# A change to a kernel

A Trainium2 kernel in raw Bass for eight cores. Each change is traced through the code before it is run; then its result is given, and at the end why.

## The inputs

From the reference program:

~~~python
kernel_name = 'mk_metaformer_d1_conv_nhwc512_r4_8652d1'
~~~

The reference program's inputs, by name, type and shape, before any split over the cores:

~~~text
x: float32 [32, 56, 56, 128]
L0_conv_w1: float32 [1, 1, 128, 64]
L0_conv_g1: float32 [64]
L0_conv_b1: float32 [64]
L0_conv_m1: float32 [64]
L0_conv_v1: float32 [64]
L0_conv_w2: float32 [3, 3, 2, 64]
L0_conv_g2: float32 [64]
L0_conv_b2: float32 [64]
L0_conv_m2: float32 [64]
L0_conv_v2: float32 [64]
L0_conv_w3: float32 [1, 1, 64, 128]
L0_conv_g3: float32 [128]
L0_conv_b3: float32 [128]
L0_conv_m3: float32 [128]
L0_conv_v3: float32 [128]
L0_ffn_Wa: float32 [3, 40, 40]
L0_ffn_ba: float32 [3, 40]
L0_ffn_Ws: float32 [3, 40, 40]
L0_ffn_bs: float32 [3, 40]
~~~

## The kernel

This version passes the check below. Parts that the changes do not touch are left out, as marked.

~~~python
from contextlib import ExitStack
import numpy as np
import concourse.bass as bass
from concourse import mybir
F32 = mybir.dt.float32
BF16 = mybir.dt.bfloat16
ALU = mybir.AluOpType
ACT = mybir.ActivationFunctionType
AX_X = mybir.AxisListType.X
P = 128
CORES = 8
BATCH_ALL, HEIGHT, WIDTH, C = 32, 56, 56, 128
BATCH = BATCH_ALL // CORES
CM = 64
HALF = CM // 2
PAIRS = BATCH // 2
NJ, NQ = 7, 8
NPAIR = (NJ + 1) // 2
NK, NO = 4, 2
RING = HEIGHT // (NK * NO)
GROUPS = PAIRS * RING
NT = NJ * P
NH = NT // NO
WPAD = 2
WROW = NJ * NQ * 2
WSLOT = WPAD + WROW
WLEN = RING * NK * WSLOT + 2 * WPAD
WIN_ROWS = (1, 2, 0, 3)
GE = 40
UNITS = 3
U0 = GE + 1
U1 = GE + 2
FW = 32
FB = UNITS * FW
NB = 3
NOUT = 6
YROWS = 32
YSTEP = 11
NIBBLE = 16
BN_EPS = 0.001
LN1_EPS, LN2_EPS = 1e-6, 1e-5
ROUND = float(2 ** 23)
BIG = float(2 ** 100)
F_NIB, F_HI, F_MID, F_LO, F_ONE, F_OFF = 0, 9, 15, 19, 21, 24
BEHIND = 5
ACT_TILES, ACT_FIRST, FIRST = 3, 2, 5
BASE_TILES, LAST_TILES, LAST = 1, 5, 4
LAST_FREE = 3
WARM = 6
KEEP_WARM = 5
STEPS = GROUPS + 12
FILLED, DRAINS = 6, 14
N_VAR = 1
N_LN = N_VAR + 4
N_RS = 3
N_FEAT = 17
F_READ = 5
N_POST = 10
K_ID, K_W16, K_IOTA, K_EPS, K_NHALF, K_PART = 0, 128, 176, 192, 206, 207
K_END = K_PART + 3
E_BN = K_END
E_W1 = E_BN + 4 * 4
EARLY = E_W1 + CM
# ... lines 64 to 68 left out
LATE = L_L2 + (2 * NB - 1) * YROWS
def build(nc, x, early, late, out):
    ctx = ExitStack()
    with ctx:
        def sb(name, shape, dt=F32):
            return ctx.enter_context(nc.sbuf_tensor(name, shape, dt))
        def sem(name):
            return ctx.enter_context(nc.semaphore(name))
# ... lines 77 to 84 left out
        l1_sb = late_sb[0:UNITS * U0, L_L1:L_L2].rearrange("p (s n) -> p s n", s=2)
        l2_sb = late_sb[0:UNITS * U1, L_L2:LATE].rearrange("p (b n) -> p b n", n=YROWS)
        warm = sb("warm", [P, 1])
        bn_scale = sb("bn_scale", [P, 4])
# ... lines 89 to 107 left out
        o_sb = sb("o_sb", [P, RING, NJ, C])
        feat = sb("feat", [P, RING, NB * FB], BF16)
        picks = sb("picks", [P, RING, NJ, 2])
        stats = sb("stats", [P, RING, 2, 2 * NPAIR, 3])
# ... lines 112 to 127 left out
        notadd = sb("notadd", [P, NJ])
        ft_sb = sb("ft_sb", [FB, 2, NB * P], BF16)
        h0_sb = sb("h0_sb", [UNITS * U0, 3, 4 * P])
        h1_sb = sb("h1_sb", [UNITS * U1, 5 * P])
        yt_sb = sb("yt_sb", [NB * YROWS, P])
        both = sb("both", [P, NJ, 3, 2])
        ysel = sb("ysel", [P, NJ, 3])
        yclip = sb("yclip", [P, NJ, 3])
        active = sb("active", [P, NJ])
        yround = sb("yround", [P, NJ, 2])
        target = sb("target", [P, NJ, 2])
        hot = sb("hot", [P, NJ, 2, NIBBLE])
        pt = ctx.enter_context(nc.psum_tensor("pt", [P, 1024], F32))
        p3 = ctx.enter_context(nc.psum_tensor("p3", [P, 1024], F32))
        p1 = ctx.enter_context(nc.psum_tensor("p1", [P, 512], F32))
        p2 = ctx.enter_context(nc.psum_tensor("p2", [P, 512], F32))
        ph0 = ctx.enter_context(nc.psum_tensor("ph0", [P, 512], F32))
        pm = ctx.enter_context(nc.psum_tensor("pm", [P, 512], F32))
        ph1 = pm
        pyt = p1[0:NB * YROWS, 0:P]
        py = pt[:, NT:NT + NB * YROWS]
        early_loaded = sem("early_loaded")
        late_loaded = sem("late_loaded")
        warm_ready = sem("warm_ready")
        x_loaded = [sem(f"x_loaded{v}") for v in range(RING)]
        rows_copied = [sem(f"rows_copied{v}") for v in range(RING)]
        out_stored = [sem(f"out_stored{v}") for v in range(RING)]
        bn_folded = sem("bn_folded")
        bn3_psum = sem("bn3_psum")
        setup_steps = sem("setup_steps")
        rings_cleared = sem("rings_cleared")
        stats1_taken = sem("stats1_taken")
        stats2_taken = sem("stats2_taken")
        ln_steps = sem("ln_steps")
        std_ready = sem("std_ready")
# ... lines 163 to 166 left out
        c1_psum = sem("c1_psum")
        win_ready = sem("win_ready")
        c2_psum = sem("c2_psum")
        h2_ready = sem("h2_ready")
        c3_psum = sem("c3_psum")
        x1_steps = sem("x1_steps")
        feat_steps = sem("feat_steps")
        ft_psum = sem("ft_psum")
# ... lines 175 to 178 left out
        h1_ready = sem("h1_ready")
        yt_psum = sem("yt_psum")
        yt_ready = sem("yt_ready")
        y_psum = sem("y_psum")
        base_ready = sem("base_ready")
# ... lines 184 to 187 left out
        CONV3_SETUP = BN3_DIAG + 1 + 2 * NO
        N_SETUP = CONV3_SETUP + 9 + UNITS + 2
        N_BN = 5
        N_CLEARED = 7
        BN_SCALE1, BN_SCALE2, BN_SCALE3 = 0, 2, 3
        def at(g, count, stage, *part):
            if 0 <= g < count:
                stage(g, *part)
        def base_tiles(g):
            return LAST_TILES if g >= GROUPS - LAST else BASE_TILES
        def act_tiles(g):
            return ACT_FIRST if 1 <= g < FIRST else ACT_TILES
        def feature_rows(g):
            return (p2 if g >= GROUPS - LAST_FREE else ph0)[0:FB, 0:NB * P // 2].bitcast(BF16)
        def layer0_bank(g, c):
            return p3[:, 512:1024] if c == 1 and g >= GROUPS - LAST_FREE else ph0
        with nc.Block() as block:
            @block.sync
            def _(sp):
                def load(g):
                    pair, v = divmod(g, RING)
                    if g >= RING:
                        sp.wait_ge(x1_steps, 2 * (g - RING + 1))
                    if g == 2:
                        sp.dma_start(late_sb[:], late).then_inc(late_loaded, 16)
                    sp.dma_start(x_sb[:, v].rearrange("p j c -> p (j c)"), x[g]).then_inc(x_loaded[v], 16)
                def copy_rows(g):
                    pair, v = divmod(g, RING)
                    sp.wait_ge(win_ready, 2 * g + 2)
                    k = NK * v
                    n = NK - 1 if v == RING - 1 else NK
                    sp.dma_start(win[CM:CM + HALF, :, WSLOT * (k + 1):WSLOT * (k + 1 + n)],
                                 win[HALF:CM, :, WSLOT * k:WSLOT * (k + n)]).then_inc(rows_copied[v], 16)
                    n = 1 if v == 0 else 0
                    sp.dma_start(win[CM + HALF:P, :, WSLOT * (k - 1 + n):WSLOT * (k + NK - 1)],
                                 win[0:HALF, :, WSLOT * (k + n):WSLOT * (k + NK)]).then_inc(rows_copied[v], 16)
                def store(g):
                    pair, v = divmod(g, RING)
                    sp.wait_ge(post_steps, N_POST * (g + 1))
                    sp.dma_start(out[g], o_sb[:, v].rearrange("p j c -> p (j c)")).then_inc(out_stored[v], 16)
                for step in range(STEPS):
                    if step < FILLED:
                        at(step, GROUPS, load)
                        at(step - 4, GROUPS, copy_rows)
                    elif step < DRAINS:
                        at(step, GROUPS, load)
                        at(step - 4, GROUPS, copy_rows)
                        at(step - 11, GROUPS, store)
                    else:
                        at(step - 4, GROUPS, copy_rows)
                        at(step - 11, GROUPS, store)
                for v in range(RING):
                    sp.wait_ge(out_stored[v], 16 * PAIRS)
            @block.tensor
            def _(pe):
                def warm_up(_):
                    for n in range(WARM):
                        nc.tensor.matmul(pm[:].rearrange("p (n c) -> p n c", c=P), ones[:], ones[:, None, :].to_broadcast([P, 4, P]),
                                         start=True, stop=True)
                def keep_warm(_):
                    nc.tensor.matmul(pm[:, 0:2 * P].rearrange("p (n c) -> p n c", c=P), ones[:], ones[:, None, :].to_broadcast([P, 2, P]),
                                     start=True, stop=True)
# ... lines 250 to 252 left out
                def spread_conv3(_):
                    pe.wait_ge(setup_steps, BN3_DIAG)
                    nc.tensor.matmul(p3[:, 0:2 * C], ones[:], diag[:], start=True, stop=True).then_inc(bn3_psum, 1)
                def transpose(g):
                    v = g % RING
                    pe.wait_ge(z_ready, g + 1)
                    pe.wait_ge(z_act_ready, g + 1)
                    if g >= 1:
                        pe.wait_ge(zt_ready, g)
                    shown = g - 8
                    if shown >= 0:
                        pe.wait_ge(post_steps, N_POST * shown + 1)
                    for j in range(NJ):
                        last = nc.tensor.transpose(pt[:, P * j:P * j + P], z_sb[:, v, j], ident)
                    last.then_inc(zt_psum, 1)
                def conv1(g):
                    v = g % RING
                    pe.wait_ge(zt_ready, g + 1)
                    if g >= 1:
                        pe.wait_ge(win_ready, 2 * g)
                    shown = min(g - 7, GROUPS - 1)
                    if shown >= 0:
                        pe.wait_ge(yt_ready, shown + 1)
                    for h in range(2):
                        for o in range(NO):
                            b = NO * h + o
                            last = nc.tensor.matmul(p1[32 * b:32 * b + 32, 0:NH].rearrange("p (j a) -> p j a", j=NJ),
                                                    w1_sb[:, HALF * h:HALF * h + HALF], zt_sb[:, v, :, 64 * o:64 * o + 64],
                                                    start=True, stop=True)
                    last.then_inc(c1_psum, 1)
                def conv2(g, dx):
                    pair, v = divmod(g, RING)
                    if dx == 0:
                        if g == 0:
                            pe.wait_ge(late_loaded, 16)
                        pe.wait_ge(win_ready, 2 * g + 2)
                        if v == 0:
                            pe.wait_ge(rows_copied[v], 32 * (pair + 1))
# ... lines 291 to 296 left out
                        rows = win[:, h, first:first + NK * WSLOT].rearrange("p (k a) -> p k a", a=WSLOT)[:, :, 0:WROW]
                        for o in range(NO):
                            b = NO * o + h
                            last = nc.tensor.matmul(p2[32 * b:32 * b + 32, 0:NH].rearrange("p (k a) -> p k a", k=NK),
                                                    v2_sb[:, h, dx + 1, HALF * o:HALF * o + HALF], rows,
                                                    start=(dx == 0), stop=(dx == -1))
                    if dx == -1:
                        last.then_inc(c2_psum, 1)
                def conv3(g):
                    v = g % RING
                    pe.wait_ge(h2_ready, 2 * (g + 1))
                    if g == 0:
                        pe.wait_ge(setup_steps, CONV3_SETUP)
                    if g >= 1:
                        pe.wait_ge(x1_steps, 2 * g - 1)
                    for j in range(NJ):
                        for o in range(NO):
                            last = nc.tensor.matmul(p3[CM * o:CM * o + CM, P * j:P * j + P], h2_sb[:, j, o], w3_sb[:, o],
                                                    start=True, stop=True)
                    last.then_inc(c3_psum, 1)
                def features(g):
                    v = g % RING
                    pe.wait_ge(feat_steps, N_FEAT * (g + 1))
                    if g == 0:
                        pe.wait_ge(setup_steps, N_SETUP)
                    if g >= GROUPS - LAST_FREE:
                        pe.wait_ge(h2_ready, 2 * GROUPS)
                        pe.wait_ge(ft_ready, g)
                    elif g >= 1:
                        pe.wait_ge(h0_ready, 3 * g)
                    for b in range(NB):
                        last = nc.tensor.transpose(feature_rows(g)[:, P * b:P * b + P], feat[:, v, FB * b:FB * b + FB], ident_bf[:])
                    last.then_inc(ft_psum, 1)
                def cols(c):
                    return (0, 2 * P) if c < 2 else (2 * P, P)
                def layer0(g, c):
                    v = g % RING
                    if c == 0:
                        pe.wait_ge(ft_ready, g + 1)
                    if c > 0 and g >= GROUPS - LAST_FREE:
                        if c == 1:
                            pe.wait_ge(x1_steps, 2 * GROUPS - 1)
                        else:
                            pe.wait_ge(h0_ready, 3 * g + 1)
                    elif c > 0 or g >= 1:
                        pe.wait_ge(h0_ready, 3 * g + c)
                    lo, n = cols(c)
                    for p in range(2):
                        last = nc.tensor.matmul(layer0_bank(g, c)[0:UNITS * U0, n * p:n * p + n], l0_sb[:, c, p], ft_sb[:, g % 2, lo:lo + n],
                                                start=True, stop=True)
                    last.then_inc(h0_psum, 1)
                def layer1(g, c):
                    if c == 0 and g >= 1:
                        pe.wait_ge(h1_ready, 2 * g)
                    if c == 2:
                        pe.wait_ge(h1_ready, 2 * g + 1)
                    pe.wait_ge(h0_ready, 3 * g + c + 1)
                    lo, n = cols(c)
                    first = 2 * P if c == 1 else 0
                    for p in range(2):
                        last = nc.tensor.matmul(ph1[0:UNITS * U1, first:first + n], l1_sb[:, p], h0_sb[:, c, n * p:n * p + n],
                                                start=(p == 0), stop=(p == 1))
                    last.then_inc(h1_psum, 1)
                def layer2(g):
                    v = g % RING
                    pe.wait_ge(h1_ready, 2 * g + 2)
                    if g >= 1:
                        pe.wait_ge(yt_ready, g)
                    newest = min(g + 6, GROUPS - 1)
                    if newest >= 0:
                        pe.wait_ge(win_ready, 2 * (newest + 1))
                    for c, b in ((0, 0), (0, 1), (2, 2), (1, 0), (1, 1)):
                        w = l2_sb[:, 2 * b + (c if b < 2 else 0)]
                        last = nc.tensor.matmul(pyt[YROWS * b:YROWS * (b + 1)], w, h1_sb[:, 2 * P * c + P * (b % 2):2 * P * c + P * (b % 2) + P],
                                                start=(c != 1), stop=(c != 0), skip_group_check=True)
                    last.then_inc(yt_psum, 1)
                def outputs(g):
                    v = g % RING
                    pe.wait_ge(yt_ready, g + 1)
                    if g >= 1:
                        pe.wait_ge(post_steps, N_POST * (g - 1) + 1)
                    t = min(g + 7, GROUPS - 1)
                    if t >= 0:
                        pe.wait_ge(zt_ready, t + 1)
                    nc.tensor.transpose(py, yt_sb[:], ident[0:NB * YROWS, 0:NB * YROWS]).then_inc(y_psum, 1)
                for step in range(STEPS):
                    if step < FILLED:
                        at(step - 2, GROUPS, transpose)
                        at(step - 5, GROUPS, conv2, 0)
                        at(step - 5, GROUPS, conv2, 1)
                        at(step - 3, 1, spread_conv3)
                        at(step - 5, GROUPS, conv2, -1)
                        at(step - 2, KEEP_WARM, keep_warm)
                        at(step - 2, GROUPS, conv1)
                        at(step - 5, GROUPS, conv3)
                    elif step < DRAINS:
                        at(step - 5, GROUPS, conv2, 0)
                        at(step - 8, GROUPS, features)
                        at(step - 9, GROUPS, layer1, 2)
                        at(step - 10, GROUPS, outputs)
                        at(step - 5, GROUPS, conv2, 1)
                        at(step - 8, GROUPS, layer0, 0)
                        at(step - 5, GROUPS, conv2, -1)
                        at(step - 2, GROUPS, transpose)
                        at(step - 8, GROUPS, layer1, 0)
                        at(step - 8, GROUPS, layer0, 1)
                        at(step - 9, GROUPS, layer2)
                        at(step - 2, KEEP_WARM, keep_warm)
                        at(step - 5, GROUPS, conv3)
                        at(step - 2, GROUPS, conv1)
                        at(step - 8, GROUPS, layer0, 2)
                        at(step - 8, GROUPS, layer1, 1)
                    else:
                        at(step - 8, GROUPS, features)
                        at(step - 5, GROUPS, conv2, 0)
                        at(step - 10, GROUPS, outputs)
                        at(step - 9, GROUPS, layer1, 2)
                        at(step - 8, GROUPS, layer0, 0)
                        at(step - 5, GROUPS, conv2, 1)
                        at(step - 2, GROUPS, transpose)
                        at(step - 5, GROUPS, conv2, -1)
                        at(step - 8, GROUPS, layer0, 1)
                        at(step - 9, GROUPS, layer2)
                        at(step - 8, GROUPS, layer1, 0)
                        at(step - 5, GROUPS, conv3)
                        at(step - 2, GROUPS, conv1)
                        at(step - 8, GROUPS, layer0, 2)
                        at(step - 8, GROUPS, layer1, 1)
            @block.scalar
            def _(act):
                act.dma_start(early_sb[:], early).then_inc(early_loaded, 16)
                act.wait_ge(warm_ready, 1)
                nc.scalar.activation(warm[:], warm[:], ACT.Sqrt)
                def zt_out(g):
                    v = g % RING
                    act.wait_ge(zt_psum, g + 1)
                    if g >= RING:
                        act.wait_ge(c1_psum, g - RING + 1)
                    nc.scalar.copy(zt_sb[:, v].rearrange("p j t -> p (j t)"), pt[:, 0:NT]).then_inc(zt_ready, 1)
                def win_out(g, h):
                    v = g % RING
                    if h == 0:
# ... lines 439 to 445 left out
                    dst = win[0:CM, h, WSLOT * NK * v:WSLOT * NK * (v + 1)].rearrange("p (k a) -> p k a", a=WSLOT)[:, :, WPAD:]
                    nc.scalar.activation(dst, p1[block, 0:NH].rearrange("p (a k) -> p k a", k=NK), ACT.Relu,
                                         scale=bn_scale[block, BN_SCALE1 + h:BN_SCALE1 + h + 1],
                                         bias=bn_bias[block, BN_SCALE1 + h:BN_SCALE1 + h + 1]).then_inc(win_ready, 1)
                def h2_out(g):
                    v = g % RING
                    act.wait_ge(c2_psum, g + 1)
                    if g >= 1:
                        act.wait_ge(c3_psum, g)
                    for o in range(NO):
                        rows = slice(CM * o, CM * o + CM)
                        nc.scalar.activation(h2_sb[rows, :, o].rearrange("p j (a k) -> p j a k", k=NK),
                                             p2[rows, 0:NH].rearrange("p (k j a) -> p j a k", k=NK, j=NJ), ACT.Relu,
                                             scale=bn_scale[rows, BN_SCALE2:BN_SCALE2 + 1],
                                             bias=bn_bias[rows, BN_SCALE2:BN_SCALE2 + 1]).then_inc(h2_ready, 1)
                def normalise_act(g, part):
                    v = g % RING
                    if part == 0:
                        act.wait_ge(rs_steps, N_RS * (g + 1))
                        if g >= RING:
                            act.wait_ge(x1_steps, 2 * (g - RING + 1))
                    for j in range(1) if part == 0 else range(1, act_tiles(g)):
                        last = nc.scalar.activation(z_sb[:, v, j], x_sb[:, v, j], ACT.Identity,
                                                    scale=rs_sb[:, v, 0, j:j + 1], bias=rs_sb[:, v, 1, j:j + 1])
                    if part == 1:
                        last.then_inc(z_act_ready, 1)
                def base_act(g, part):
                    v = g % RING
                    w = (v + BEHIND) % RING
                    if part == 0:
                        act.wait_ge(rs_steps, N_RS * (g + BEHIND + 1))
                        act.wait_ge(feat_steps, N_FEAT * g + F_READ)
                    half = (base_tiles(g) + 1) // 2
                    for j in range(half) if part == 0 else range(half, base_tiles(g)):
                        nc.scalar.activation(o_sb[:, v, j], o_sb[:, v, j], ACT.Identity,
                                             scale=rs_sb[:, w, 2, NJ + j:NJ + j + 1],
                                             bias=rs_sb[:, w, 1, NJ + j:NJ + j + 1]).then_inc(base_act_ready, 1)
                def ft_out(g):
                    v = g % RING
                    act.wait_ge(ft_psum, g + 1)
                    if g >= 2:
                        act.wait_ge(h0_psum, 3 * (g - 1))
                    nc.scalar.copy(ft_sb[:, g % 2], feature_rows(g)).then_inc(ft_ready, 1)
                def h0_out(g, c):
                    v = g % RING
                    n = 4 * P if c < 2 else 2 * P
                    act.wait_ge(h0_psum, 3 * g + c + 1)
                    if g >= 1:
                        act.wait_ge(h1_psum, 3 * (g - 1) + c + 1)
                    nc.scalar.activation(h0_sb[:, c, 0:n], layer0_bank(g, c)[0:UNITS * U0, 0:n], ACT.Relu).then_inc(h0_ready, 1)
                def h1_out(g, part):
                    lo, n = ((0, 4 * P), (4 * P, P))[part]
                    act.wait_ge(h1_psum, 3 * g + 2 + part)
                    if g >= 1:
                        act.wait_ge(yt_psum, g)
                    nc.scalar.activation(h1_sb[:, lo:lo + n], ph1[0:UNITS * U1, 0:n], ACT.Relu).then_inc(h1_ready, 1)
                def yt_out(g):
                    v = g % RING
                    act.wait_ge(yt_psum, g + 1)
                    if g >= 1:
                        act.wait_ge(y_psum, g)
                    nc.scalar.copy(yt_sb[:], pyt).then_inc(yt_ready, 1)
                def roots(n):
                    w = n % RING
                    act.wait_ge(ln_steps, N_LN * n + N_VAR)
                    nc.scalar.activation(std[:], veps[:, w], ACT.Sqrt).then_inc(std_ready, 1)
                for step in range(STEPS):
                    if step < FILLED:
                        at(step - 2, GROUPS, normalise_act, 0)
                        at(step - 2, GROUPS, normalise_act, 1)
                        at(step - 1, GROUPS + BEHIND, roots)
                        at(step - 3, GROUPS, win_out, 0)
                        at(step - 3, GROUPS, win_out, 1)
                        at(step - 2, GROUPS, zt_out)
                        at(step - 5, GROUPS, h2_out)
                    elif step < DRAINS:
                        at(step - 2, GROUPS, normalise_act, 0)
                        at(step - 9, GROUPS, h1_out, 0)
                        at(step - 2, GROUPS, normalise_act, 1)
                        at(step - 8, GROUPS, ft_out)
                        at(step - 3, GROUPS, win_out, 0)
                        at(step - 9, GROUPS, h1_out, 1)
                        at(step - 3, GROUPS, win_out, 1)
                        at(step - 8, GROUPS, h0_out, 0)
                        at(step - 5, GROUPS, h2_out)
                        at(step - 8, GROUPS, base_act, 0)
                        at(step - 8, GROUPS, base_act, 1)
                        at(step - 2, GROUPS, zt_out)
                        at(step - 1, GROUPS + BEHIND, roots)
                        at(step - 9, GROUPS, yt_out)
                        at(step - 8, GROUPS, h0_out, 1)
                        at(step - 8, GROUPS, h0_out, 2)
                    else:
                        at(step - 3, GROUPS, win_out, 0)
                        at(step - 8, GROUPS, base_act, 0)
                        at(step - 8, GROUPS, base_act, 1)
                        at(step - 9, GROUPS, h1_out, 0)
                        at(step - 8, GROUPS, ft_out)
                        at(step - 2, GROUPS, normalise_act, 0)
                        at(step - 2, GROUPS, normalise_act, 1)
                        at(step - 9, GROUPS, h1_out, 1)
                        at(step - 8, GROUPS, h0_out, 0)
                        at(step - 3, GROUPS, win_out, 1)
                        at(step - 5, GROUPS, h2_out)
                        at(step - 2, GROUPS, zt_out)
                        at(step - 1, GROUPS + BEHIND, roots)
                        at(step - 8, GROUPS, h0_out, 1)
                        at(step - 9, GROUPS, yt_out)
                        at(step - 8, GROUPS, h0_out, 2)
            @block.gpsimd
            def _(pool):
                nc.gpsimd.memset(ones[:], 1.0).then_inc(rings_cleared, 1)
                pads = win[:, :, WSLOT:-WSLOT - 2 * WPAD].rearrange("p h (k a) -> p h k a", a=WSLOT)[:, :, :, 0:WPAD]
                nc.gpsimd.memset(pads, 0.0).then_inc(rings_cleared, 1)
                nc.gpsimd.memset(win[:, :, 0:WSLOT], 0.0).then_inc(rings_cleared, 1)
                nc.gpsimd.memset(win[:, :, -WSLOT - 2 * WPAD:], 0.0).then_inc(rings_cleared, 1)
                nc.gpsimd.memset(feat[:], 0.0).then_inc(rings_cleared, 1)
                nc.gpsimd.memset(h2_sb[:], 0.0).then_inc(rings_cleared, 1)
                nc.gpsimd.memset(l0_sb[:], 0.0).then_inc(rings_cleared, 1)
                pool.wait_ge(early_loaded, 16)
                gain, shift, mean, var = (bn_sb[:, n] for n in range(4))
                nc.gpsimd.tensor_scalar(bn_tmp[:], var, 1.0, BN_EPS, ALU.mult, ALU.add).then_inc(bn_folded, 1)
                pool.wait_ge(bn_folded, 1)
                nc.gpsimd.tensor_tensor(bn_bias[:], bn_tmp[:], neg_half.to_broadcast([P, 4]), ALU.pow).then_inc(bn_folded, 1)
# ... lines 570 to 575 left out
                def scales(n):
                    w = n % RING
                    pool.wait_ge(ln_steps, N_LN * (n + 1))
                    nc.gpsimd.tensor_scalar(rs_sb[:, w, 3].rearrange("p (n j) -> p n j", n=2), stats[:, w, :, 0:NJ, 1], -1.0, 1.0,
                                            ALU.mult, ALU.mult).then_inc(rs_steps, 1)
                    nc.gpsimd.tensor_scalar(rs_sb[:, w, 2], rs_sb[:, w, 0], 1.0, 1.0, ALU.mult, ALU.add).then_inc(rs_steps, 1)
                    pool.wait_ge(rs_steps, N_RS * n + 1)
                    nc.gpsimd.tensor_tensor(rs_sb[:, w, 1], rs_sb[:, w, 0], rs_sb[:, w, 3], ALU.mult).then_inc(rs_steps, 1)
                def base_pool(g, part):
# ... lines 585 to 590 left out
                    half = (first + NJ) // 2
                    for j in range(first, half) if part == 0 else range(half, NJ):
                        last = nc.gpsimd.tensor_scalar(o_sb[:, v, j], o_sb[:, v, j], rs_sb[:, w, 2, NJ + j:NJ + j + 1],
                                                       rs_sb[:, w, 1, NJ + j:NJ + j + 1], ALU.mult, ALU.add)
                    if part == 1:
                        last.then_inc(base_ready, 1)
                def normalise(g):
                    v = g % RING
                    pool.wait_ge(rs_steps, N_RS * (g + 1))
                    if g >= RING:
                        pool.wait_ge(x1_steps, 2 * (g - RING + 1))
                    pool.nop(nofuse=True)
                    for j in range(act_tiles(g), NJ):
                        last = nc.gpsimd.tensor_scalar(z_sb[:, v, j], x_sb[:, v, j], rs_sb[:, v, 0, j:j + 1],
                                                       rs_sb[:, v, 1, j:j + 1], ALU.mult, ALU.add)
                    last.then_inc(z_ready, 1)
                for step in range(STEPS):
                    if step < FILLED:
                        at(step, GROUPS + BEHIND, scales)
                        at(step, GROUPS, normalise)
                    elif step < DRAINS:
                        at(step - 8, GROUPS, base_pool, 1)
                        at(step, GROUPS + BEHIND, scales)
                        at(step, GROUPS, normalise)
                        at(step - 7, GROUPS, base_pool, 0)
                    else:
                        at(step - 8, GROUPS, base_pool, 1)
                        at(step, GROUPS + BEHIND, scales)
                        at(step - 7, GROUPS, base_pool, 0)
            @block.vector
            def _(dve):
# ... lines 622 to 624 left out
                def fold_conv3(_):
                    dve.wait_ge(bn_folded, N_BN)
                    nc.vector.tensor_scalar(diag[:, 0:C], ident, bn_scale[:, BN_SCALE3:BN_SCALE3 + 1], None, ALU.mult).then_inc(setup_steps, 1)
                    nc.vector.tensor_scalar(diag[:, C:2 * C], ident, bn_bias[:, BN_SCALE3:BN_SCALE3 + 1], None, ALU.mult).then_inc(setup_steps, 1)
                def split_conv3(_):
                    k = BN3_DIAG
                    dve.wait_ge(late_loaded, 16)
                    dve.wait_ge(rings_cleared, N_CLEARED)
                    dve.wait_ge(bn3_psum, 1)
                    nc.vector.tensor_tensor(w3_sb[:], w3_raw[:, None, :].to_broadcast([P, NO, C]),
                                            p3[:, None, 0:C].to_broadcast([P, NO, C]), ALU.mult).then_inc(setup_steps, 1)
                    dve.wait_ge(setup_steps, k + 1)
                    for o in range(NO):
                        row = CM * (1 - o)
                        nc.vector.tensor_copy(w3_sb[row:row + 1, o], p3[row:row + 1, C:2 * C]).then_inc(setup_steps, 1)
                        nc.vector.memset(h2_sb[row:row + 1, :, o], 1.0).then_inc(setup_steps, 1)
                def split_layer0(_):
# ... lines 642 to 670 left out
                def pair_of(tiles, i):
                    if 2 * i + 1 < NJ:
                        return tiles[:, 2 * i:2 * i + 2].rearrange("p t c -> p c t")
                    return tiles[:, 2 * i, :, None].to_broadcast([P, C, 2])
                def stats1(g, i):
                    pair, v = divmod(g, RING)
                    if i == 0:
                        dve.wait_ge(x_loaded[v], 16 * (pair + 1))
                    last = nc.vector.bn_stats(stats[:, v, 0, 2 * i:2 * i + 2].rearrange("p t s -> p (t s)"), pair_of(x_sb[:, v], i))
                    if i == NPAIR - 1:
                        last.then_inc(stats1_taken, 1)
                def stats2(g, i):
                    v = g % RING
                    if i == 0:
                        dve.wait_ge(x1_steps, 2 * (g + 1))
                    last = nc.vector.bn_stats(stats[:, (v + BEHIND) % RING, 1, 2 * i:2 * i + 2].rearrange("p t s -> p (t s)"),
                                              pair_of(o_sb[:, v], i))
                    if i == NPAIR - 1:
                        last.then_inc(stats2_taken, 1)
                def moments(n):
                    w = n % RING
                    if n == 0:
                        dve.wait_ge(early_loaded, 16)
                    dve.wait_ge(stats1_taken, min(n, GROUPS - 1) + 1)
                    if n >= BEHIND:
                        dve.wait_ge(stats2_taken, n - BEHIND + 1)
                    if n >= RING:
                        dve.wait_ge(z_ready, n - RING + 1)
                        dve.wait_ge(z_act_ready, n - RING + 1)
                    nc.vector.scalar_tensor_tensor(veps[:, w].rearrange("p (n j) -> p n j", n=2), stats[:, w, :, 0:NJ, 2], 1.0 / C,
                                                   eps.rearrange("p (n j) -> p n j", n=2), ALU.mult, ALU.add).then_inc(ln_steps, 1)
                def inverse(n, part):
                    w = n % RING
                    k = N_LN * n + N_VAR
                    if part == 0:
                        dve.wait_ge(std_ready, n + 1)
                        nc.vector.reciprocal(inv[:], std[:]).then_inc(ln_steps, 1)
                    elif part == 1:
                        dve.wait_ge(ln_steps, k + 1)
                        nc.vector.scalar_tensor_tensor(half_sq[:], inv[:], -0.5, inv[:], ALU.mult, ALU.mult).then_inc(ln_steps, 1)
                    elif part == 2:
                        dve.wait_ge(ln_steps, k + 2)
                        nc.vector.tensor_tensor(near_one[:], half_sq[:], veps[:, w], ALU.mult).then_inc(ln_steps, 1)
                    else:
                        dve.wait_ge(ln_steps, k + 3)
                        old = n - RING - BEHIND
# ... lines 717 to 720 left out
                def residual(g, part):
                    pair, v = divmod(g, RING)
                    z = z_sb[:, v].rearrange("p j c -> p (j c)")
                    if part == 0:
                        dve.wait_ge(c3_psum, g + 1)
                        nc.vector.tensor_tensor(z, p3[:, 0:NT], z, ALU.add).then_inc(x1_steps, 1)
                    else:
                        dve.wait_ge(x1_steps, 2 * g + 1)
                        if g >= RING:
                            dve.wait_ge(out_stored[v], 16 * pair)
                        nc.vector.scalar_tensor_tensor(o_sb[:, v].rearrange("p j c -> p (j c)"), z, 0.0, x_sb[:, v].rearrange("p j c -> p (j c)"),
                                                       ALU.max, ALU.add).then_inc(x1_steps, 1)
                def features(g, part):
                    v = g % RING
# ... lines 735 to 738 left out
                    def spread(ap, n):
                        return ap[:, :, :, None].to_broadcast([P, NJ, ap.shape[2], n])
                    def each(ap, n):
                        return ap[:, :, None].to_broadcast([P, NJ, n])
                    if part == 0:
                        dve.wait_ge(ln_steps, N_LN * (g + BEHIND + 1))
                        nc.vector.tensor_tensor(tvar[:], veps[:, w, NJ:], rs_sb[:, w, 0, NJ:], ALU.mult).then_inc(feat_steps, 1)
                        dve.wait_ge(rs_steps, N_RS * (g + BEHIND + 1))
                        nc.vector.tensor_tensor(cen[:], o_sb[:, v, :, 45:47], each(rs_sb[:, w, 3, NJ:], 2), ALU.add).then_inc(feat_steps, 1)
                    elif part == 1:
                        dve.wait_ge(feat_steps, k + 1)
                        nc.vector.scalar_tensor_tensor(thr[:], tvar[:], 0.5, stats[:, w, 1, 0:NJ, 1], ALU.mult, ALU.add).then_inc(feat_steps, 1)
                        dve.wait_ge(feat_steps, k + 2)
                        nc.vector.tensor_tensor(yv[:], cen[:], each(rs_sb[:, w, 0, NJ:], 2), ALU.mult).then_inc(feat_steps, 1)
                    elif part == 2:
                        dve.wait_ge(feat_steps, k + 3)
                        nc.vector.scalar_tensor_tensor(flags[:], o_sb[:, v, :, 0:64], 1.0, each(thr[:], 64),
# ... lines 756 to 759 left out
                        nc.vector.tensor_copy(f[:, :, F_HI:F_MID].rearrange("p t (a n) -> p t a n", n=3), spread(yv[:], 3)).then_inc(feat_steps, 1)
                    elif part == 3:
                        if g == 0:
                            dve.wait_ge(setup_steps, N_SETUP)
# ... lines 764 to 770 left out
                        nc.vector.tensor_tensor(m[:, :, 0], flags[:, :, 0], flags[:, :, 1], ALU.mult).then_inc(feat_steps, 1)
                    elif part == 4:
                        dve.wait_ge(feat_steps, k + 7)
                        nc.vector.tensor_reduce(best[:], hits[:].rearrange("p t (a n) -> p t a n", n=NIBBLE), AX_X, ALU.min).then_inc(feat_steps, 1)
                        dve.wait_ge(feat_steps, k + 8)
                        nc.vector.tensor_copy(f[:, :, F_MID:F_LO].rearrange("p t (a n) -> p t a n", n=2), spread(rest[:], 2)).then_inc(feat_steps, 1)
                        dve.wait_ge(feat_steps, k + 9)
                        nc.vector.tensor_tensor(notadd[:], flags[:, :, 0], m[:, :, 0], ALU.subtract).then_inc(feat_steps, 1)
                    elif part == 5:
                        dve.wait_ge(feat_steps, k + 10)
                        nc.vector.tensor_scalar(some[:], best[:], 0.0, None, ALU.is_lt).then_inc(feat_steps, 1)
# ... lines 782 to 784 left out
                        nc.vector.tensor_tensor(m[:, :, 1], notadd[:], flags[:, :, 2], ALU.mult).then_inc(feat_steps, 1)
                    else:
                        dve.wait_ge(feat_steps, k + 13)
                        nc.vector.scalar_tensor_tensor(f[:, :, F_NIB:F_HI].rearrange("p t (a n) -> p t a n", n=3), spread(best[:], 3), float(NIBBLE),
# ... lines 789 to 791 left out
                def post(g, part):
# ... lines 793 to 795 left out
                    if part == 0:
# ... lines 797 to 799 left out
                        nc.vector.tensor_tensor(active[:], m[:, :, 0], m[:, :, 1], ALU.add).then_inc(post_steps, 1)
                    elif part == 1:
                        dve.wait_ge(post_steps, k + 1)
                        nc.vector.tensor_tensor(ysel[:], both[:, :, :, 0], both[:, :, :, 1], ALU.add).then_inc(post_steps, 1)
                    elif part == 2:
                        dve.wait_ge(post_steps, k + 3)
                        nc.vector.tensor_scalar(yclip[:], ysel[:], 0.0, float(NIBBLE - 1), ALU.max, ALU.min).then_inc(post_steps, 1)
                    elif part == 3:
                        dve.wait_ge(post_steps, k + 4)
                        nc.vector.tensor_scalar(yround[:], yclip[:, :, 0:2], ROUND, ROUND, ALU.add, ALU.subtract).then_inc(post_steps, 1)
                    elif part == 4:
                        dve.wait_ge(post_steps, k + 5)
                        nc.vector.scalar_tensor_tensor(target[:], yround[:], 1.0, active[:, :, None].to_broadcast([P, NJ, 2]),
                                                             ALU.add, ALU.mult).then_inc(post_steps, 1)
                    elif part == 5:
                        dve.wait_ge(post_steps, k + 6)
                        nc.vector.tensor_tensor(hot[:], iota1[:, None, None, :].to_broadcast([P, NJ, 2, NIBBLE]),
# ... lines 817 to 909 left out
def _constants():
    k = np.zeros((P, K_END), np.float32)
    k[:, K_ID:K_ID + P] = np.eye(P)
    k[:, K_W16:K_W16 + 48] = np.tile(np.arange(-16, 0), 3)
    k[:, K_IOTA:K_IOTA + 16] = np.arange(1, 17)
    k[:, K_EPS:K_EPS + NJ] = LN1_EPS
    k[:, K_EPS + NJ:K_EPS + 2 * NJ] = LN2_EPS
    k[:, K_NHALF] = -0.5
    for row, part in _feature_parts():
        for t in range(UNITS):
            k[FW * t + row, K_PART + part] = 1.0
    return k
def _feature_parts():
    rows = [(F_NIB + 3 * a + n, n) for a in range(3) for n in range(3)]
    rows += [(F_HI + 3 * a + n, n) for a in range(2) for n in range(3)]
    rows += [(F_MID + 2 * a + n, n) for a in range(2) for n in range(2)]
    rows += [(F_LO + a, 0) for a in range(2)]
    rows += [(F_ONE + n, n) for n in range(3)]
    rows += [(F_OFF + a, 0) for a in range(2)]
    return rows
# ... lines 930 to 947 left out
def _place(inputs):
# ... lines 949 to 951 left out
    for n, part in enumerate("gbmv"):
        p1, p2, p3 = f[part + "1"], f[part + "2"], f[part + "3"]
        bn[:, n, 0] = np.tile(p1[:HALF], 4)
        bn[:, n, 1] = np.tile(p1[HALF:], 4)
        bn[:, n, 2] = np.tile(p2, 2)
# ... lines 957 to 965 left out
    l0 = np.tile(_layer0(W, bias).transpose(2, 0, 1, 3), (UNITS, 1, 1, 1))
# ... lines 967 to 973 left out
        def head(t, m, row, which):
            l2[t, :GE, m, row] = W[p][2][which]
            l2[t, GE + p, m, row] = bias[p][2][which]
# ... lines 977 to 992 left out
    w3 = np.tile(f["w3"].reshape(CM, C), (NO, 1))
# ... lines 994 to 996 left out
IMAGE_DIMS = (PAIRS, 2, RING, NK, NO, NJ, NQ, C)
GROUP_ORDER = (0, 2, 4, 6, 1, 3, 5, 7)
def _to_groups(images):
    return np.ascontiguousarray(images.reshape(IMAGE_DIMS).transpose(GROUP_ORDER)).reshape(GROUPS, P, NT)
def _from_groups(groups):
    dims = [IMAGE_DIMS[d] for d in GROUP_ORDER]
    return groups.reshape(dims).transpose(np.argsort(GROUP_ORDER)).reshape(BATCH, HEIGHT, WIDTH, C)
def kernel(**inputs):
    import concourse.bacc as bacc
    from concourse.bass_utils import run_bass_kernel_spmd as run
    nc = bacc.Bacc("TRN2", target_bir_lowering=False, num_devices=CORES)
    weights = {f"{n}_dram": a for n, a in _place({n: a for n, a in inputs.items() if n != "x"}).items()}
    x = np.asarray(inputs["x"]).reshape(CORES, BATCH, HEIGHT, WIDTH, C)
    per_core = [{"x_dram": _to_groups(x[core]), **weights} for core in range(CORES)]
    args = [nc.dram_tensor(n, a.shape, mybir.dt.from_np(a.dtype), kind="ExternalInput").ap() for n, a in per_core[0].items()]
    args.append(nc.dram_tensor("out_dram", (GROUPS, P, NT), F32, kind="ExternalOutput").ap())
    build(nc, *args)
    results = run(nc, per_core, core_ids=list(range(CORES))).results
    return np.concatenate([_from_groups(r["out_dram"]) for r in results], axis=0)
~~~

## The check

Each version is built for the chip and then run in the instruction-level simulator with its race detector on. The run must end, and the outputs must be finite and agree with the reference within bounds. A version can fail by a data race, a semaphore race, a deadlock, NaN or inf, wrong values, a read of memory that it has not written, or a refusal by the build. The simulator fills memory that was never written with NaN and refuses most reads of bytes that still belong to an earlier tile.

## Change 1, to the kernel above

~~~diff
--- before.py
+++ after.py
@@ -144,7 +144,7 @@
         ph0 = ctx.enter_context(nc.psum_tensor("ph0", [P, 512], F32))
         pm = ctx.enter_context(nc.psum_tensor("pm", [P, 512], F32))
         ph1 = pm
-        pyt = p1[0:NB * YROWS, 0:P]
+        pyt = p3[0:NB * YROWS, NT:NT + P]
         py = pt[:, NT:NT + NB * YROWS]
         early_loaded = sem("early_loaded")
         late_loaded = sem("late_loaded")
@@ -200,7 +200,7 @@
         def feature_rows(g):
             return (p2 if g >= GROUPS - LAST_FREE else ph0)[0:FB, 0:NB * P // 2].bitcast(BF16)
         def layer0_bank(g, c):
-            return p3[:, 512:1024] if c == 1 and g >= GROUPS - LAST_FREE else ph0
+            return p1[:] if c == 1 and g >= GROUPS - LAST_FREE else ph0
         with nc.Block() as block:
             @block.sync
             def _(sp):
@@ -270,9 +270,6 @@
                     pe.wait_ge(zt_ready, g + 1)
                     if g >= 1:
                         pe.wait_ge(win_ready, 2 * g)
-                    shown = min(g - 7, GROUPS - 1)
-                    if shown >= 0:
-                        pe.wait_ge(yt_ready, shown + 1)
                     for h in range(2):
                         for o in range(NO):
                             b = NO * h + o
@@ -335,7 +332,7 @@
                         pe.wait_ge(ft_ready, g + 1)
                     if c > 0 and g >= GROUPS - LAST_FREE:
                         if c == 1:
-                            pe.wait_ge(x1_steps, 2 * GROUPS - 1)
+                            pe.wait_ge(win_ready, 2 * GROUPS)
                         else:
                             pe.wait_ge(h0_ready, 3 * g + 1)
                     elif c > 0 or g >= 1:
@@ -362,9 +359,6 @@
                     pe.wait_ge(h1_ready, 2 * g + 2)
                     if g >= 1:
                         pe.wait_ge(yt_ready, g)
-                    newest = min(g + 6, GROUPS - 1)
-                    if newest >= 0:
-                        pe.wait_ge(win_ready, 2 * (newest + 1))
                     for c, b in ((0, 0), (0, 1), (2, 2), (1, 0), (1, 1)):
                         w = l2_sb[:, 2 * b + (c if b < 2 else 0)]
                         last = nc.tensor.matmul(pyt[YROWS * b:YROWS * (b + 1)], w, h1_sb[:, 2 * P * c + P * (b % 2):2 * P * c + P * (b % 2) + P],
@@ -391,19 +385,19 @@
                         at(step - 5, GROUPS, conv3)
                     elif step < DRAINS:
                         at(step - 5, GROUPS, conv2, 0)
+                        at(step - 5, GROUPS, conv2, 1)
+                        at(step - 5, GROUPS, conv2, -1)
                         at(step - 8, GROUPS, features)
                         at(step - 9, GROUPS, layer1, 2)
                         at(step - 10, GROUPS, outputs)
-                        at(step - 5, GROUPS, conv2, 1)
                         at(step - 8, GROUPS, layer0, 0)
-                        at(step - 5, GROUPS, conv2, -1)
                         at(step - 2, GROUPS, transpose)
                         at(step - 8, GROUPS, layer1, 0)
                         at(step - 8, GROUPS, layer0, 1)
                         at(step - 9, GROUPS, layer2)
                         at(step - 2, KEEP_WARM, keep_warm)
+                        at(step - 2, GROUPS, conv1)
                         at(step - 5, GROUPS, conv3)
-                        at(step - 2, GROUPS, conv1)
                         at(step - 8, GROUPS, layer0, 2)
                         at(step - 8, GROUPS, layer1, 1)
                     else:
@@ -511,47 +505,47 @@
                     nc.scalar.activation(std[:], veps[:, w], ACT.Sqrt).then_inc(std_ready, 1)
                 for step in range(STEPS):
                     if step < FILLED:
-                        at(step - 2, GROUPS, normalise_act, 0)
-                        at(step - 2, GROUPS, normalise_act, 1)
                         at(step - 1, GROUPS + BEHIND, roots)
-                        at(step - 3, GROUPS, win_out, 0)
-                        at(step - 3, GROUPS, win_out, 1)
+                        at(step - 2, GROUPS, zt_out)
+                        at(step - 1, GROUPS, normalise_act, 0)
+                        at(step - 1, GROUPS, normalise_act, 1)
+                        at(step - 2, GROUPS, win_out, 0)
+                        at(step - 2, GROUPS, win_out, 1)
+                        at(step - 5, GROUPS, h2_out)
+                    elif step < DRAINS:
+                        at(step - 8, GROUPS, ft_out)
+                        at(step - 9, GROUPS, h1_out, 1)
+                        at(step - 8, GROUPS, h0_out, 0)
+                        at(step - 1, GROUPS + BEHIND, roots)
                         at(step - 2, GROUPS, zt_out)
                         at(step - 5, GROUPS, h2_out)
-                    elif step < DRAINS:
-                        at(step - 2, GROUPS, normalise_act, 0)
-                        at(step - 9, GROUPS, h1_out, 0)
-                        at(step - 2, GROUPS, normalise_act, 1)
-                        at(step - 8, GROUPS, ft_out)
-                        at(step - 3, GROUPS, win_out, 0)
-                        at(step - 9, GROUPS, h1_out, 1)
-                        at(step - 3, GROUPS, win_out, 1)
-                        at(step - 8, GROUPS, h0_out, 0)
-                        at(step - 5, GROUPS, h2_out)
+                        at(step - 9, GROUPS, yt_out)
+                        at(step - 8, GROUPS, h0_out, 1)
+                        at(step - 2, GROUPS, win_out, 0)
+                        at(step - 2, GROUPS, win_out, 1)
+                        at(step - 8, GROUPS, h0_out, 2)
+                        at(step - 1, GROUPS, normalise_act, 0)
+                        at(step - 8, GROUPS, h1_out, 0)
+                        at(step - 1, GROUPS, normalise_act, 1)
                         at(step - 8, GROUPS, base_act, 0)
                         at(step - 8, GROUPS, base_act, 1)
+                    else:
+                        at(step - 8, GROUPS, ft_out)
+                        at(step - 9, GROUPS, h1_out, 1)
+                        at(step - 8, GROUPS, h0_out, 0)
                         at(step - 2, GROUPS, zt_out)
                         at(step - 1, GROUPS + BEHIND, roots)
+                        at(step - 5, GROUPS, h2_out)
+                        at(step - 8, GROUPS, h0_out, 1)
                         at(step - 9, GROUPS, yt_out)
-                        at(step - 8, GROUPS, h0_out, 1)
+                        at(step - 1, GROUPS, normalise_act, 0)
+                        at(step - 2, GROUPS, win_out, 0)
+                        at(step - 2, GROUPS, win_out, 1)
                         at(step - 8, GROUPS, h0_out, 2)
-                    else:
-                        at(step - 3, GROUPS, win_out, 0)
+                        at(step - 1, GROUPS, normalise_act, 1)
+                        at(step - 8, GROUPS, h1_out, 0)
                         at(step - 8, GROUPS, base_act, 0)
                         at(step - 8, GROUPS, base_act, 1)
-                        at(step - 9, GROUPS, h1_out, 0)
-                        at(step - 8, GROUPS, ft_out)
-                        at(step - 2, GROUPS, normalise_act, 0)
-                        at(step - 2, GROUPS, normalise_act, 1)
-                        at(step - 9, GROUPS, h1_out, 1)
-                        at(step - 8, GROUPS, h0_out, 0)
-                        at(step - 3, GROUPS, win_out, 1)
-                        at(step - 5, GROUPS, h2_out)
-                        at(step - 2, GROUPS, zt_out)
-                        at(step - 1, GROUPS + BEHIND, roots)
-                        at(step - 8, GROUPS, h0_out, 1)
-                        at(step - 9, GROUPS, yt_out)
-                        at(step - 8, GROUPS, h0_out, 2)
             @block.gpsimd
             def _(pool):
                 nc.gpsimd.memset(ones[:], 1.0).then_inc(rings_cleared, 1)
~~~

### Trace

1. Hunks in order.
 - `pyt` moves from `p1[0:96, 0:128]` to `p3[0:96, 896:1024]` (NT = 896).
 - `layer0_bank` for c == 1 in the last three groups moves from `p3[:, 512:1024]` to `p1`.
 - `conv1` loses its `yt_ready` wait.
 - `layer0` c == 1 in the tail waits for `win_ready >= 28` instead of `x1_steps`.
 - `layer2` loses its `win_ready` wait.
 - The PE middle loop moves conv2 to the front and puts conv1 before conv3.
 - The ACT loops are reordered: `normalise_act` at step-1, `win_out` at step-2, `h1_out` part 0 at step-8. Semaphores: z_act_ready, win_ready, h1_ready, std_ready, zt_ready, yt_ready.

2. Numbers. RING = 7, GROUPS = 14, STEPS = 26, NT = 896. `p3` is [128, 1024] fp32, which is two 2 KiB banks: columns 0–511 and 512–1023. `pyt` ends at column 1024, so it is in bounds and inside the second bank. `conv3` writes columns 0–895, so its tiles j = 4, 5, 6 (columns 512–895) lie in that same second bank, on all four quadrants. `pyt` covers quadrants 0–2. The bytes are disjoint, but bank and quadrants are shared.

3. Accumulation in the shared bank. Can a `start=True` of `conv3` clear the bits of `layer2`'s open group? `layer2` issues (0,0), (0,1), (2,2) with start, then (1,0), (1,1) without, back to back. Each b has its own 32-partition quadrant, and no conv3 matmul lies between. Matmuls run in program order on the PE. `layer2`'s own starts clear only bits, and conv3 never accumulates. Values are safe here.

4. `layer0` c == 1 in the tail, using `p1`. conv1(13) is issued in PE step 15, and layer0(11,1) in step 19. The wait `win_ready, 2 * GROUPS` covers the last ACT read of `p1` by `win_out`. The previous group's `h0_out(g-1, 1)` read is covered because layer0(g,0) first waits `h0_ready, 3 * g`. `pyt` no longer lies in `p1`. This closes, and conv1's removed wait is unneeded for `p1`, since `win_ready, 2 * g` protects the previous conv1 output.

5. Does the new ACT order deadlock? Middle step s on ACT runs ft_out(s-8), h1_out(s-9,1), h0_out(s-8,0), roots(s-1), zt_out(s-2), h2_out(s-5), yt_out(s-9), h0_out(s-8,1), win_out(s-2), h0_out(s-8,2), normalise_act(s-1,0), h1_out(s-8,0), normalise_act(s-1,1), base_act(s-8).
 - PE step s runs conv2(s-5), features(s-8), layer1(s-9,2), outputs(s-10), layer0(s-8,0), transpose(s-2), layer1(s-8,0), layer0(s-8,1), layer2(s-9), conv1(s-2), conv3(s-5), layer0(s-8,2), layer1(s-8,1).
 - layer1(s-9,2) needs `h1_ready` 2(s-9)+1, from h1_out(s-9,0), now at the end of ACT step s-1. That needs layer1(s-9,1), the last PE item of step s-1.
 - transpose(s-2) needs normalise_act(s-2), ACT step s-1.
 - roots(s-1) needs moments(s-1), hence `stats2_taken` s-5, hence residual(s-6), whose conv3(s-6) is in PE step s-1.
 - normalise_act(s-1) needs scales(s-1), which follows roots(s-1), placed earlier.
 - conv1(s-2) needs zt_out(s-2), and win_out(s-2) needs conv1(s-2); both precede in the right sense. No cycle appears in the printed lines; the DVE loop and parts of `win_out` and `conv2` are left out.

6. Coverage at the loop seams. normalise_act runs g = 0–4 in steps 1–5 and g = 5 in step 6. win_out runs g = 0–3 in steps 2–5 and g = 4 in step 6. h1_out part 0 begins at step 8 with g = 0. Tail: h1_out(13,0) at step 21, (13,1) and yt_out(13) at step 22, below 26. No group is skipped or doubled.

7. Who orders `yt_out` against `conv3` in the second bank of `p3`? Step 9 is the first trip: PE issues layer2(0), conv1(7), conv3(4). ACT issues h2_out(4), then yt_out(0).
 - yt_out(0): `act.wait_ge(yt_psum, g + 1)`, so it may read `p3[0:96, 896:1024]` any time after layer2(0).
 - conv3(4): `pe.wait_ge(h2_ready, 2 * (g + 1))` = 10, met by h2_out(4), which is in front of yt_out(0) on ACT; `pe.wait_ge(x1_steps, 2 * g - 1)` = 7, met by residual(3,0).
 - conv1(7), in between, waits for `zt_ready` 8 and `win_ready` 14. zt_out(7) also precedes yt_out(0) on ACT; win_out(6) belongs to the previous step.
 - The removed line would have required `yt_ready >= 1` at exactly this conv1(7), before conv3(4) in the new order. The next PE wait on yt_ready is in outputs(0), step 10.
 So conv3(4)'s writes to columns 512–895 and ACT's read of columns 896–1023 of one bank are ordered by nothing.

8. Is that a fault although the columns differ? The Trainium skill, PSUM page, says that two engines on the same bank and quadrant at once collide, even on disjoint columns of the bank, and that guarding must be by bank and quadrant rather than by address. The code's own `py`, in columns 896–991 of `pt` beside the transposes, is guarded in that way: `outputs` waits for `zt_ready`, and `transpose` waits for `post_steps, N_POST * shown + 1`. `pyt` has no equivalent.

9. Other direction: layer2(0) writing while DVE reads `p3[:, 0:NT]` in residual(3,0). conv3(3) ran in step 8, and its `x1_steps >= 7` is awaited on the PE only by conv3(4), after layer2(0). layer2(0) itself waits for `h1_ready` 2. transpose(7) has shown = -1, so no post wait. An indirect order through features(1) depends on the unprinted DVE loop, so this one stays possible rather than proved.

10. Middle and last trips. At s = 13, conv3(8) waits for h2_out(8) and residual(7,0), while yt_out(4) is behind h2_out(8) on ACT: the same gap. In the tail, s = 14, ACT runs h2_out(9), h0_out(6,1), yt_out(5), and PE runs layer2(5), layer1(6,0), conv3(9). layer1(6,0) waits for h1_out(5,1) and h0_out(6,0), both ahead of yt_out(5). The gap repeats through s = 18, the last conv3.

11. Additionally, residual(4,0) reads the bank after conv3(4) with nothing tying it to yt_out(0): a DVE read against an ACT read, the same kind of collision.

12. Weighing. Scheduling, accumulation and the `p1` reuse close. The missing order between yt_out(s-9) and conv3(s-5) in one bank is certain from printed waits, first at step 9, with layer2 against residual a second candidate. The bytes never overlap, so values would survive a checker that looks only at addresses. The forecast is a PSUM bank conflict reported as a data race.

Verdict before the run: it fails with a data race (chance of passing: 20 in 100).

### Result

The version failed with a data race.

~~~text
PsumBankConflict: PSUM bank conflict (core 0): PE WRITE(p3) and the earlier DVE READ(p3) both use PSUM bank 3, partitions 0-31, and nothing orders them: the earlier instruction is DVE instruction #157 and engine PE is only synchronized with DVE instructions through #155.
Prior Instruction I-2509 : DVE TensorTensor wait:S[c3_psum]>=4 out=[dt.float32@z_sb_set+2688:[[6272, 128], [1, 896]]] in=[dt.float32@p3_set:[[1024, 128], [1, 896]], dt.float32@z_sb_set+2688:[[6272, 128], [1, 896]]] op=AluOpType.add  update:S[x1_steps]++1
Current Instruction I-469 :  PE Matmult wait:S[h1_ready]>=2 out=[dt.float32@p3_set+896:[[1024, 32], [1, 128]]] in=[dt.float32@h1_sb_set:[[640, 126], [1, 128]], dt.float32@late_sb_set+928:[[1088, 126], [1, 32]]] start_tensor_calc=True stop_tensor_calc=False tile_size=(128, 32) tile_position=(0, 0) 
~~~

## Trying a fix

Step 9 describes this pair: I-469 is `layer2(0)`, I-2509 is `residual(3, 0)`, `c3_psum` 4, in bank 3. `layer2` needs the newest residual's `x1_steps`; `conv3` needs `yt_ready` for step 7's gap, which also orders step 11's two readers.

~~~diff
--- before.py
+++ after.py
@@ -307,4 +307,6 @@
                     if g >= 1:
                         pe.wait_ge(x1_steps, 2 * g - 1)
+                    if g >= 4:
+                        pe.wait_ge(yt_ready, g - 3)
                     for j in range(NJ):
                         for o in range(NO):
@@ -360,4 +362,6 @@
                     if g >= 1:
                         pe.wait_ge(yt_ready, g)
+                    newest = min(g + 3, GROUPS - 1)
+                    pe.wait_ge(x1_steps, 2 * newest + 1)
                     for c, b in ((0, 0), (0, 1), (2, 2), (1, 0), (1, 1)):
                         w = l2_sb[:, 2 * b + (c if b < 2 else 0)]
~~~

Each writer of the bank now waits for its last reader: 7 counts of `x1_steps` before `layer2(0)`, one of `yt_ready` before `conv3(4)`. Deadlock is the new risk, but `roots(s-1)` already needs `residual(s-6)` and precedes `yt_out(s-9)` on ACT, while `yt_out(s-9)` needs only PE work ahead of `conv3(s-5)`. Left-out ring guards in `win_out` and the DVE loop could still hide a second fault from the reordering. Chance of passing: 80 in 100.

The patched version passed the check.

The run confirms that both waits build and end without deadlock. It tests neither alone, so the `yt_ready` hunk is unproven, and the version was not run on a chip. It cures the fault; `layer2` loses overlap with `residual`, `conv3` with `yt_out`. The forecast's "needs only PE work" holds for the waits of `yt_out(s-9)` itself; by ACT's queue order it also needs DVE work, since `roots(s-1)`, ahead of it, waits for `ln_steps`. Restoring `conv1`'s wait would guard `conv3` only through step 13.

## Why change 1 failed

The rule is the PSUM skill page's: guard by bank and quadrant. It says a PE write beside a VectorE read there collides even on disjoint columns, so on a chip the run would end with a collision error, and the reader could get wrong data, whenever the two overlap in time. Before the change `pyt` lay in `p1`, guarded by the deleted `win_ready` wait in `layer2` and the deleted `yt_ready` wait in `conv1`. After it nothing orders the write of `layer2(0)` after the read of `residual(3, 0)`: on the PE the wait for `x1_steps` >= 7 stands only in `conv3(4)`, which PE issues later.

The trace in hindsight. The forecast was right. Step 9 named the reported pair but left it "possible rather than proved", because the DVE loop is left out. The message settles that doubt.

Step 12 put `yt_out` against `conv3` in front and made `layer2` against residual "a second candidate". The run reports that second pair: both are first met in loop step 9, where layer2(0) precedes conv3(4) on PE.

The pair of step 7 holds in the printed code. That of step 11 is only likely, since the order of the DVE loop is left out. No run shows either. The patched version has neither, since conv3(4) waits `yt_ready` >= 1 and residual(4,0) follows conv3(4).

To carry over. When a PSUM tile moves into the unused columns of another tensor's bank, list every engine's accesses to that bank in the quadrants that the tile covers, reads as well as writes, and find what orders each new access against those of the other engines, before it and after it.
